# A change to a kernel

A Trainium2 kernel in raw Bass. Each change is traced through the code before it is run; then its result is given, and at the end why.

## The inputs

From the reference program:

~~~python
kernel_name = 'mk_gnn_preln_d4_gnn_r32_5a32ae'
~~~

The reference program's inputs, by name, type and shape:

~~~text
x: float32 [3125, 256]
src: int32 [50000]
dst: int32 [50000]
edge_attr_64: float32 [50000, 64]
edge_weight: float32 [50000]
L0_gnn_W_l1: float32 [256, 256]
L0_gnn_b1: float32 [256]
L0_gnn_W_r1: float32 [256, 256]
L0_gnn_W_l2: float32 [256, 256]
L0_gnn_b2: float32 [256]
L0_gnn_W_r2: float32 [256, 256]
L1_gnn_W: float32 [256, 256]
L1_gnn_b: float32 [256]
L2_gnn_W_message: float32 [320, 256]
L2_gnn_mlp_W0: float32 [256, 256]
L2_gnn_mlp_b0: float32 [256]
L2_gnn_mlp_W1: float32 [256, 256]
L2_gnn_mlp_b1: float32 [256]
L2_gnn_mlp_W2: float32 [256, 256]
L2_gnn_mlp_b2: float32 [256]
L2_gnn_ln_aggr_scale: float32 [256]
L2_gnn_ln_aggr_bias: float32 [256]
L2_gnn_ln_out_scale: float32 [256]
L2_gnn_ln_out_bias: float32 [256]
L3_gnn_W_self: float32 [256, 256]
L3_gnn_W_neigh: float32 [256, 256]
~~~

## The kernel

This version passes the check below. Parts that the changes do not touch are left out, as marked.

~~~python
from contextlib import ExitStack
import numpy as np
import concourse.bass as bass
from concourse import mybir
from concourse.alu_op_type import AluOpType as ALU
F32, F16, BF16, I32 = mybir.dt.float32, mybir.dt.float16, mybir.dt.bfloat16, mybir.dt.int32
ACT = mybir.ActivationFunctionType
AX = mybir.AxisListType
P = 128
N, D, E, DE = 3125, 256, 50000, 64
NT = -(-N // P)
NR = N - (NT - 1) * P
# ... lines 13 to 16 left out
PER = P // G
NG = NT * PER
# ... lines 19 to 22 left out
ZW = 2 * D + 2
# ... lines 24 to 26 left out
NPAIR = NT // 2
# ... lines 28 to 30 left out
CR = 2
PH_START, PH_SAGE1, PH_SAGE2, PH_GCN, PH_INTER, PH_MAXK = range(6)
LN_EPS, LN_EPS_INTER = 1e-5, 1e-6
SCALE_CONV = 8 + 1 + 5 + 5
SCALES = SCALE_CONV + 2 * 10
H_SCALE = 2048.0
SB = 5
# ... lines 38 to 42 left out
def build(nc, x, src, dst, edge_attr, edge_weight, w, out):
    ctx = ExitStack()
    with ctx:
        def sb(name, shape, dt):
            return ctx.enter_context(nc.sbuf_tensor(name, shape, dt))
        def sem(name):
            return ctx.enter_context(nc.semaphore(name))
        cnt_dram = nc.dram_tensor("cnt_blocks", (NT * P, NT * P), F16, kind="Internal").ap()
# ... lines 51 to 54 left out
        XW, ZF = NT * D, -(-NT * ZW // 16) * 8
        BLKF = NT * P
# ... lines 57 to 61 left out
        X = region(0, XW).rearrange("p (n d) -> p n d", d=D)
        R_ = region(o_r, XW).rearrange("p (n d) -> p n d", d=D)
        ZH = [region(o, NT * ZW // 2).bitcast(F16) for o in (o_z0, o_z1)]
        ZFULL = [region(o, XW) for o in (o_z0, o_z1)]
        BLK32 = [region(o_blk + b * BLKF, BLKF) for b in range(2)]
        BLK16 = [region(o_blk + b * BLKF, BLKF // 2).bitcast(F16) for b in range(2)]
# ... lines 68 to 78 left out
        late = {}
# ... lines 80 to 86 left out
        W_early = sb("W_early", [P, 2, 2, 2 * D], F32)
        b_early = sb("b_early", [P, 2, D], F32)
# ... lines 89 to 102 left out
        work = sb("work", [P, 13, D], F32)
        stage_c = [work[:, :, :].rearrange("p a d -> p (a d)")[
            :, b * BLKF // 2:(b + 1) * BLKF // 2].bitcast(F16).rearrange("p (t s) -> p t s", s=GW) for b in range(2)]
        hrow = [work[:, b, :] for b in range(2)]
        hT = [work[:, 2 + b, :] for b in range(2)]
        top_row = work[:, 4, :]
        GT = work[:, 6:8, :]
        YT = work[:, 8, :]
# ... lines 111 to 124 stand in the diff
            (scale_f[:, k, 8:9], scale_f[:, k, 9:10]) for k in range(3))
        rdeg_conv = sb("rdeg_conv", [P, NT], F32)
        rdeg = sb("rdeg", [P, NT], F32)
        stat = sb("stat", [P, 2, EB], F32)
        scan = work[0:1, 4:8, :].rearrange("o (a b) d -> o a (b d)", a=2)
# ... lines 130 to 133 left out
        ps = ctx.enter_context(nc.psum_tensor("ps", [P, 8, 512], F32))
        agg = [ps[:, b, :] for b in range(2)]
        tp = [ps[:, 2 + b, 0:D] for b in range(2)]
        mmo = [ps[:, 4 + b, :] for b in range(2)]
        mlp_ps = ps[:, 6, 0:D]
        conv_t, conv_ps = ps[:, 6, :], ps[:, 7, 0:D]
        tv = ps[:, 7, 0:D]
        tb = [ps[:, 2 + b, D:2 * D] for b in range(2)]
# ... lines 142 to 144 left out
        s_const = sem("constants_ready")
# ... lines 146 to 162 left out
        s_made = sem("sets_begun_by_pool")
        s_used = sem("onehots_used")
        s_built = sem("tile_built")
        s_taken = sem("built_counts_taken")
        s_takenW = sem("built_weights_taken")
        s_store_c = [sem(f"count_block_stored{b}") for b in range(2)]
# ... lines 169 to 173 left out
        s_x = [sem(f"x_loaded{j}") for j in range(NT // SB)]
        s_xpad = sem("x_padding_set")
        s_ones = sem("degree_ones_set")
# ... lines 177 to 182 stand in the diff
        s_tp = sem("rows_transposed")
        s_hT = sem("transpose_copied")
        s_mm = sem("rows_multiplied")
        s_z0 = sem("first_part_ready")
        s_zD = sem("rows_of_dve_ready")
        s_z2 = sem("first_norm_second_part_ready")
# ... lines 189 to 207 left out
        def wait(e, s, v):
            if not isinstance(v, int):
                e.wait_ge(s, e.snap(v))
            elif v > 0:
                e.wait_ge(s, v)
# ... lines 213 to 228 left out
        def drained(e):
            def step(ins):
                e.drain()
# ... lines 232 to 241 left out
        def one(ap, n):
            return ap[:, n:n + 1] if isinstance(n, int) else ap[:, bass.ds(n, 1)]
        def span(ap, start, width):
            return ap[:, start:start + width] if isinstance(start, int) else ap[:, bass.ds(start, width)]
        def node(ap, n):
            return ap[:, n, :] if isinstance(n, int) else ap[:, bass.ds(n, 1), :].rearrange("p a d -> p (a d)")
# ... lines 248 to 265 left out
        def walk(e, kind, c, per_edge_tile, after=None, before=None):
            _, packed = nc.values_load_multi_w_load_instructions(
                tab[0:1, c * PER:(c + 1) * PER] if isinstance(c, int) else tab[0:1, bass.ds(c * PER, PER)],
                engines=[kind], min_val=1, max_val=(ET - 1) * 512 + ET,
                skip_runtime_bounds_check_because="the table is clamped to it")
            for i in range(PER):
                lo = bounded(e.snap(packed[i] >> 9), 0, ET - 1)
                hi = bounded(e.snap(packed[i] & 511), 1, ET)
                if before:
                    before(i)
                with e.Fori(lo, hi, RING) as t:
                    k = e.snap(step_of[kind], min_val=0, max_val=1 << 20)
                    for u in range(RING):
                        per_edge_tile(k, u, t + u, i)
                    e.reg_add(step_of[kind], step_of[kind], RING)
                if after:
                    after(i)
        def one_tile_late(take, c, par):
            def after(t):
                if t:
                    take(c, par, t - 1)
                elif not isinstance(c, int):
                    take(c - 1, 1 - par, PER - 1)
            return after
        def start_walk(e, kind):
            if kind not in step_of:
                step_of[kind] = e.alloc_register("sets")
            e.reg_mov(step_of[kind], 0)
        @block.sync
        def _(sp):
# ... lines 296 to 318 left out
            for j, at in enumerate(range(0, NT, SB)):
                n = min(SB, NT - 1 - at)
                sp.dma_start(X[:, at:at + n, :], x[at * P:(at + n) * P, :].rearrange("(n p) d -> p n d", p=P)
                             ).then_inc(s_x[j], 16)
            sp.dma_start(X[0:NR, NT - 1, :], x[(NT - 1) * P:N, :]).then_inc(s_x[NT // SB - 1], 16)
# ... lines 324 to 336 left out
            def store(c, par):
                pad_edges(c)
                wait(sp, s_taken, c * PER + (PER + CR))
                sp.dma_start(cnt_dram[bass.ds(c * P, P), :].rearrange("(t d) (g s) -> (d g) t s", d=G, g=SG),
                             stage_c[par]).then_inc(s_store_c[par], 16)
                wait(sp, s_takenW, c * PER + (PER + CR))
                sp.sem_inc(s_made, 1)
                sp.dma_start(wgt_dram[bass.ds(c * P, P), :].rearrange("(t d) (g s) -> (d g) t s", d=G, g=SG),
                             stage_w[par]).then_inc(s_store_w[par], 16)
# ... lines 346 to 351 stand in the diff
                             ("mlp2", "L2_gnn_mlp_W2")):
                sp.dma_start(wk(late[name], D), w[of].rearrange("(k p) n -> p k n", p=P)).then_inc(s_wlate, 16)
            sp.dma_start(wk(late["W_msg"], D), w["L2_gnn_W_message"][0:D, :].rearrange("(k p) n -> p k n", p=P)
                         ).then_inc(s_wlate, 16)
            sp.dma_start(late["W_edge"][0:DE, :], w["L2_gnn_W_message"][D:D + DE, :]).then_inc(s_wlate, 16)
            for h, of in enumerate(("L3_gnn_W_neigh", "L3_gnn_W_self")):
                sp.dma_start(wk(late["W_maxk"], 2 * D)[:, :, h * D:(h + 1) * D],
                             w[of].rearrange("(k p) n -> p k n", p=P)).then_inc(s_wlate, 16)
            for name, of in (("b_gcn", "L1_gnn_b"), ("s_out", "L2_gnn_ln_out_scale"), ("b_out", "L2_gnn_ln_out_bias")):
                sp.dma_start(late[name], w[of].rearrange("(o n) -> o n", o=1).broadcast_to([P, D])
                             ).then_inc(s_wlate, 16)
            for par in range(2):
                uses = (NT + 1 - par) // 2
                sp.wait_ge(s_store_c[par], 16 * uses)
                sp.wait_ge(s_store_w[par], 16 * uses)
            sp.wait_ge(s_eapad, 16 * (NT + 3))
            start_walk(sp, mybir.EngineType.SP)
# ... lines 369 to 371 left out
            for i in range(5):
                def load(n, q, h, par, i=i):
                    wait(sp, s_agg, q + 1)
                    if i == 2:
                        cols = wgt_dram[:, bass.ds(n * P, P)].rearrange("(b p) s -> p b s", p=P)
                        sp.dma_start(BLK32[par].rearrange("p (b s) -> p b s", s=P), cols).then_inc(s_blk[par], 16)
                        def chunk(k, t):
                            wait(sp, s_esplit, k)
                            sp.sem_inc(s_made, 1)
                            sp.dma_start(e_raw[:, :, :], eap_dram[:, bass.ds(t, EC), :]).then_inc(s_eraw, 16)
                        edge_chunks(sp, mybir.EngineType.SP, n, chunk)
                        if not (isinstance(n, int) and n == 0):
                            store_edges(n - 1)
                    elif i > 0:
                        f = turned_dram[n] if isinstance(n, int) else \
                            turned_dram[bass.ds(n, 1)].rearrange("o p f -> (o p) f")
                        sp.dma_start(BLK16[par], f).then_inc(s_blk[par], 16)
                    else:
                        if not (isinstance(n, int) and n < 2):
                            sp.sem_inc(s_made, 1)
                            wait(sp, s_store_t[par], h * 16)
                        sp.sem_inc(s_made, 1)
                        sp.dma_start_transpose(BLK16[par].rearrange("p (b d) -> p b d", d=P),
                                               cnt_dram[bass.ds(n * P, P), :]).then_inc(s_blk[par], 16)
                    if i == 3:
                        wait(sp, s_eat, n)
                        sp.dma_start(ea_now[:, 0:DE], ea_dram[bass.ds(n * P, P), :]).then_inc(s_ean, 16)
                def keep(n, h, par):
                    wait(sp, s_blk[par], h * 16 + 16)
                    sp.sem_inc(s_made, 1)
                    dst = turned_dram[n] if isinstance(n, int) else \
# ... lines 403 to 410 stand in the diff
                        keep(j * 2 - 1, j - 1, 1)
                        load(j * 2 + 1, j * 2 + 1, j, 1)
                    keep(NT - 3, NT // 2 - 1, 0)
                    load(NT - 1, NT - 1, NT // 2, 0)
# ... lines 415 to 418 left out
                elif i == 2:
                    load(0, NT * i, None, 0)
                    tiles(sp, i, load, first=1)
                else:
                    tiles(sp, i, load)
# ... lines 424 to 426 left out
            def store_out(n, g, h, par):
                wait(sp, s_done, n + 1)
                sp.dma_start(out[bass.ds(n * P, P), :], node(X, n)).then_inc(s_out, 16)
# ... lines 430 to 432 left out
            sp.dma_start(out[(NT - 1) * P:N, :], X[0:NR, NT - 1, :]).then_inc(s_out, 16)
            sp.wait_ge(s_out, 16 * NT)
        @block.gpsimd
        def _(pool):
# ... lines 437 to 442 left out
            pool.affine_select(out=ident[:, :], in_=ident[:, :], compare_op=ALU.not_equal, fill=1.0, base=0,
                               pattern=[[-1, P]], channel_multiplier=1).then_inc(s_const, 1)
            pool.iota(iota1[:, :], pattern=[[1, GW]], base=1, channel_multiplier=0,
                      allow_small_or_imprecise_dtypes=True).then_inc(s_const, 1)
            pool.iota(off_g[:, :], pattern=[[GW, NG]], base=0, channel_multiplier=0,
                      allow_small_or_imprecise_dtypes=True).then_inc(s_const, 1)
            pool.iota(off_n[:, :], pattern=[[P, NT]], base=0, channel_multiplier=0,
                      allow_small_or_imprecise_dtypes=True).then_inc(s_const, 1)
            pool.iota(nidx[:, :], pattern=[[P, 2]], base=0, channel_multiplier=1,
                      allow_small_or_imprecise_dtypes=True).then_inc(s_const, 1)
            pool.memset(zeros[:, :], 0.0).then_inc(s_const, 1)
# ... lines 454 to 465 stand in the diff
                        chain(pool.tensor_copy(w_col[:, :], col[:, C_W2, bass.ds(t, RING)]))
                    wait(pool, s_hotS, k + (u + 1))
# ... lines 468 to 484 stand in the diff
                    pool.tensor_tensor(GT[:, (l + 1) % 2, :], GT[:, l % 2, :], YT, ALU.add).then_inc(s_g, 1)
            with pool.Fori(0, NT) as n:
                mlp_sums(n)
        @block.scalar
        def _(act):
# ... lines 490 to 495 stand in the diff
            def weigh(k, u, t, i):
                wait(act, s_hotS, k + (u + 1))
                for a, c in enumerate((C_W0, C_W1)):
# ... lines 499 to 514 stand in the diff
            def copy_transpose(g, par):
                wait(act, s_tp, g + 1 + CR)
                wait(act, s_mm, g - 1 + CR)
                act.activation(hT[par], tp[par], ACT.Relu).then_inc(s_hT, 1)
            def first_z(n, g, par, z, scale=1.0):
                wait(act, s_mm, g + 1 + CR)
                act.activation(span(z, n * ZW, D), mmo[par][:, 0:D], ACT.Copy, scale=scale).then_inc(s_z0, 1)
            def row_phase(phase, z, ln, ahead=None):
# ... lines 523 to 528 left out
                def body(n, g, h, par):
                    if ahead and not (isinstance(n, int) and n == NT - 1):
                        ahead(n + 1)
                    deviation(n + ln)
                    z(n - 1, g - 1, 1 - par)
# ... lines 534 to 547 stand in the diff
                act.activation(mean_ownT, conv_t, ACT.Copy, scale=1.0 / H_SCALE).then_inc(s_moC, 1)
            def sage1(n, g, par, half, at0, at1, at2):
                if at1:
                    copy_conv(n - 1)
                if at2:
                    copy_transpose(g - 2, par)
                    first_z(n - 2, g - 2, par, ZH[1], conv_scale)
            staggered(act, PH_SAGE1, sage1)
            def whole_z(n, g, par):
                wait(act, s_mm, g + 1 + CR)
                act.activation(span(ZFULL[0], n * D, D), mmo[par][:, 0:D], ACT.Copy).then_inc(s_z0, 1)
            row_phase(PH_SAGE2, whole_z, 1)
            act.wait_ge(s_scale, SCALES)
            start_walk(act, mybir.EngineType.Activation)
            def cast_edges(k, t):
                wait(act, s_eraw, k * 16 + 16)
                wait(act, s_eused, k)
                act.activation(e_part[:, :, 0, :], e_raw[:, :, :], ACT.Copy).then_inc(s_epart, 1)
                wait(act, s_erest, k + 1)
                act.activation(e_part[:, :, 1, :], e_raw[:, :, :], ACT.Copy).then_inc(s_epart, 1)
# ... lines 568 to 571 left out
            def inner_rows(n):
                wait(act, s_tv, n + 1)
                for k in range(2):
                    a = act.activation(GT[:, 0, k * P:(k + 1) * P], tv[:, k * P:(k + 1) * P], ACT.Identity,
                                       bias=mlp_col[:, 4, k:k + 1], scale=mlp_col[:, 3, k:k + 1])
# ... lines 577 to 583 left out
            def edge_copy(n):
                wait(act, s_eat, n + 1)
                act.activation(eaT[:, :], mlp_ps[0:DE, 0:P], ACT.Copy, scale=msg_scale[0:DE, :]).then_inc(s_eac, 1)
            def take_top(n, g, par):
                wait(act, s_mm, g + 1 + CR)
                wait(act, s_zD, g - 1 + CR)
                act.activation(keep, mmo[par][:, 0:D], ACT.Copy, scale=top_scale)
                act.activation(node(R_, n), mmo[par][:, D:2 * D], ACT.Copy).then_inc(s_z0, 1)
# ... lines 592 to 609 left out
            with act.Fori(0, (NT - 3) // 2) as j:
# ... lines 611 to 614 left out
            inter(NT + 1, g0 + NT + 1, (g0 + NT + 1) % 2, back1=False, here=False)
        @block.vector
        def _(dve):
# ... lines 618 to 624 stand in the diff
            pf = [part_f[:, a].rearrange(whole) for a in range(9)]
            dve.tensor_scalar(pi[2], Dd, 4, None, ALU.arith_shift_right).then_inc(s_prep, 1)
            dve.tensor_scalar(pi[1], Dd, G - 1, None, ALU.bitwise_and).then_inc(s_prep, 1)
            dve.tensor_scalar(pf[1], Dd, 1.0, None, ALU.add).then_inc(s_prep, 1)
# ... lines 629 to 634 left out
            for g in range(2, SG):
                chain(dve.scalar_tensor_tensor(out=pf[6], in0=S, scalar=float(GW * g), in1=pf[6], op0=ALU.is_ge,
                                               op1=ALU.add))
            chain(dve.tensor_tensor(pf[7], pf[4], pf[6], ALU.subtract))
            chain(dve.tensor_scalar(pf[7], pf[7], float(GW), 1.0, ALU.mult, ALU.add))
            chain(dve.tensor_tensor(pf[7], pf[7], S, ALU.add))
            chain(dve.tensor_scalar(pf[8], pf[3], float(SG), 1.0, ALU.mult, ALU.add))
            chain(dve.tensor_tensor(pf[8], pf[8], pf[6], ALU.add))
            for a, op in enumerate((ALU.max, ALU.min)):
                dve.tensor_reduce(stat[:, a, :], part_f[:, 4], AX.X, op).then_inc(s_prep, 1)
            assert chain.v + 2 == PREP_ROWS, (chain.v, PREP_ROWS)
            for a in range(4):
                dve.wait_ge(s_prep_pe, EB * (a + 1))
                dve.tensor_copy(col[:, a, :], ps[:, a, :]).then_inc(s_prep, 1)
# ... lines 649 to 666 left out
            assert chain.v == PREP_SCAN
            dve.wait_ge(s_prep_pe, PE_TABLES + 1)
            for nb in range(2):
                first, end, both = (tab_f[:, 4 * nb + k:4 * nb + k + 1] for k in range(3))
                chain(dve.tensor_scalar(count_scratch, ps[:, 0, 0:ET], nidx[:, nb:nb + 1], None, ALU.is_lt))
                chain(dve.tensor_reduce(first, count_scratch, AX.X, ALU.add))
                chain(dve.tensor_scalar(count_scratch, ps[:, 1, 0:ET], nidx[:, nb:nb + 1], None, ALU.is_le))
                chain(dve.tensor_reduce(end, count_scratch, AX.X, ALU.add))
                chain(dve.tensor_scalar(first, first, float(ET - 1), None, ALU.min))
                chain(dve.scalar_tensor_tensor(out=end, in0=first, scalar=1.0, in1=end, op0=ALU.add, op1=ALU.max))
                chain(dve.scalar_tensor_tensor(out=both, in0=first, scalar=512.0, in1=end, op0=ALU.mult,
                                               op1=ALU.add))
            dve.wait_ge(s_prep_pe, PE_TABLES + 2)
# ... lines 680 to 686 stand in the diff
            def hot_and_take(c, half, par):
                def hot(k, u, t, i):
                    wait(dve, s_used, k + (u + 1))
                    n = c * PER + i
                    dve.tensor_scalar(part_of(u, O_S, P), iota1[:, 0:P], one(col[:, C_S, :], t), None,
# ... lines 692 to 706 stand in the diff
            def scaled(rows_, into, k):
                wait(dve, s_std, k + 1)
                chain(dve.reciprocal(rs, sd))
                return dve.tensor_scalar(into, rows_, mv[:, 0:1], rs, ALU.subtract, ALU.mult)
            def norm(rows_, into, k):
                chain(dve.bn_stats(bn, rows_))
                spread()
                dve.drain()
                return scaled(rows_, into, k)
            def hrow_free(g):
                wait(dve, s_tp, g - 1 + CR)
            def second_part(n, g, par, scale):
                wait(dve, s_z0, g + 1 + CR)
                return dve.scalar_tensor_tensor(out=span(ZH[1], n * ZW + D, D), in0=mmo[par][:, 0:D], scalar=scale,
                                                in1=span(ZH[1], n * ZW, D), op0=ALU.mult, op1=ALU.subtract)
            def agg_read(q):
                wait(dve, s_agg, q + 1 + CR)
            def agg_done():
                dve.sem_inc(s_aggfree, 1)
            def sage_post(n, g, par):
                second_part(n, g, par, conv_scale)
                dve.tensor_tensor(node(R_, n), mmo[par][:, D:2 * D], b_early[:, 1, :], ALU.add).then_inc(s_zD, 1)
# ... lines 729 to 742 left out
            step = Chain(dve, s_scale)
            def largest(k, at, W):
                c = scale_f[:, k]
                step(dve.tensor_reduce(c[:, 0:2], W, AX.X, ALU.max))
                step(dve.tensor_reduce(c[:, 2:4], W, AX.X, ALU.min))
                step(dve.scalar_tensor_tensor(out=c[:, 0:2], in0=c[:, 2:4], scalar=-1.0, in1=c[:, 0:2],
                                              op0=ALU.mult, op1=ALU.max))
                step(dve.tensor_reduce(c[:, at:at + 1], c[:, 0:2], AX.X, ALU.max))
            def across(k, many, pe_steps):
                dve.wait_ge(s_scale_pe, pe_steps)
                step(dve.tensor_reduce(scale_f[0:1, k, 10:10 + many],
                                       ps[0:1, 7, 0:many * P].rearrange("p (m c) -> p m c", c=P), AX.X, ALU.max))
                dve.wait_ge(s_scale_pe, pe_steps + 1)
            def powers(k, t):
                c, i = scale_f[:, k], scale_i[:, k]
                step(dve.tensor_scalar(c[:, 6:7], t, 1e-30, None, ALU.max))
                step(dve.tensor_scalar(i[:, 7:8], i[:, 6:7], 23, None, ALU.arith_shift_right))
# ... lines 760 to 804 stand in the diff
                chain(dve.tensor_scalar(one(rdeg, n), a[:, D:D + 1], 1.0, None, ALU.max))
                chain(dve.reciprocal(one(rdeg, n), one(rdeg, n)))
                wait(dve, s_moT, n)
                dve.tensor_scalar(mean_own[:, 0:D], a[:, 0:D], one(rdeg, n), None, ALU.mult)
                chain(dve.tensor_copy(mean_own[:, D:2 * D], node(R_, n)).then_inc(s_mo, 1))
                agg_done()
            def convolved(n, g, par):
                wait(dve, s_conv, n + 1)
# ... lines 813 to 818 stand in the diff
                    convolved(n - 1, g - 1, 1 - par)
                if at2:
                    sage_post(n - 2, g - 2, par)
            staggered(dve, PH_SAGE1, sage1)
            chain(dve.tensor_scalar(rdeg_conv[:, :], rdeg[:, :], conv_back, None, ALU.mult))
            def pre_sage2(n, g, par):
                agg_read(g - NT)
                hrow_free(g)
                chain(dve.scalar_tensor_tensor(out=urow, in0=agg[1 - par][:, 0:D], scalar=one(rdeg_conv, n),
                                               in1=node(R_, n), op0=ALU.mult, op1=ALU.add))
                agg_done()
                chain(dve.tensor_tensor(node(X, n), node(X, n), urow, ALU.add))
                norm(node(X, n), hrow[par], n + 1).then_inc(s_row, 1)
            def post_sage2(n, g, par):
                wait(dve, s_z0, g + 1 + CR)
                dve.sem_inc(s_zD, 1)
# ... lines 835 to 853 left out
            def post_gcn(n, g, par):
                second_part(n, g, par, msg_scale).then_inc(s_zD, 1)
            start_walk(dve, mybir.EngineType.DVE)
            def split_edges(c):
                def chunk(k, t):
                    wait(dve, s_eused, k)
                    chain(dve.tensor_scalar(e_key[:, :], col[:, C_T, bass.ds(t, EC)], one(off_n, c), None,
                                            ALU.subtract))
                    dve.tensor_tensor(e_hot[:, :, :], iota1[:, 0:P].rearrange("p (o d) -> p o d", o=1
                                                                              ).broadcast_to([P, EC, P]),
                                      e_key[:, :].rearrange("p (t o) -> p t o", o=1).broadcast_to([P, EC, P]),
                                      ALU.is_equal).then_inc(s_ehot, 1)
                    wait(dve, s_epart, k * 2 + 1)
                    dve.tensor_tensor(e_raw[:, :, :], e_raw[:, :, :], e_part[:, :, 0, :], ALU.subtract
                                      ).then_inc(s_erest, 1)
                    wait(dve, s_epart, k * 2 + 2)
                    dve.tensor_tensor(e_part[:, :, 2, :], e_raw[:, :, :], e_part[:, :, 1, :], ALU.subtract
                                      ).then_inc(s_esplit, 1)
# ... lines 872 to 893 left out
            def outer_and_top(n, g, par, outer=True, top=True):
# ... lines 895 to 900 left out
                if top:
                    wait(dve, s_z0, g - 1 + CR)
# ... lines 903 to 907 left out
                dve.drain()
# ... lines 909 to 912 left out
                dve.drain()
# ... lines 914 to 917 left out
                dve.drain()
                if top:
                    strike(cand)
                dve.drain()
# ... lines 922 to 925 left out
                dve.drain()
# ... lines 927 to 930 left out
                dve.drain()
# ... lines 932 to 935 left out
                dve.drain()
# ... lines 937 to 940 left out
                dve.drain()
# ... lines 942 to 946 left out
                dve.drain()
# ... lines 948 to 951 left out
                dve.drain()
                if top:
                    dve.tensor_tensor(span(ZH[0], (n - 2) * ZW + D, D), top_row, span(ZH[0], (n - 2) * ZW, D),
                                      ALU.subtract).then_inc(s_zD, 1)
# ... lines 956 to 964 left out
            with dve.Fori(0, (NT - 3) // 2) as j:
# ... lines 966 to 970 left out
            chain(dve.tensor_scalar(rdeg[:, :], rdeg[:, :], top_back, None, ALU.mult))
            def last(n, g, h, par):
                agg_read(g - NT)
                chain(dve.scalar_tensor_tensor(out=urow, in0=agg[1 - par][:, 0:D], scalar=one(rdeg, n),
                                               in1=node(R_, n), op0=ALU.mult, op1=ALU.add))
                agg_done()
                chain(dve.tensor_tensor(node(X, n), node(X, n), urow, ALU.add).then_inc(s_done, 1))
            tiles(dve, PH_MAXK, last)
        @block.tensor
        def _(pe):
            pe.sem_inc(s_used, RING)
# ... lines 982 to 988 stand in the diff
                    pe.transpose(ps[:, a % 4, c * P:(c + 1) * P], from_[:, c, :], ident[:, :]).then_inc(s_prep_pe, 1)
            for a, from_ in enumerate((part_f[:, 1], rows[:, 2], part_f[:, 8], part_f[:, 7])):
                transpose_rows_of(a, from_)
            for a in range(2):
                for c in range(EB):
                    m = pe.matmul(ps[0:1, 4 + a, c * P:(c + 1) * P], stat[:, a, c:c + 1], ident[:, :],
# ... lines 995 to 997 left out
            for k in range(2):
                m = pe.matmul(ps[:, k, 0:ET], ones_row[0:1, :], scan[0:1, k, 0:ET], start=True, stop=True)
            m.then_inc(s_prep_pe, 1)
            pe.wait_ge(s_prep, PREP_STEPS - 1)
            for k, t in enumerate((2, 6)):
                m = pe.matmul(ps[0:1, 2, k * P:(k + 1) * P], tab_f[:, t:t + 1], ident[:, :], start=True, stop=True,
# ... lines 1004 to 1010 left out
            with pe.Fori(0, NT) as c:
                def begin(i):
                    wait(pe, s_taken, c * PER + (i - 1 + CR))
                    wait(pe, s_takenW, c * PER + (i - 1 + CR))
                    clear(cnt_ps[i % 2])
                    clear(wgt_ps[i % 2])
                def add(k, u, t, i):
# ... lines 1018 to 1027 left out
                def end(i):
                    pe.matmul(cnt_ps[i % 2][:, 501:502], zeros[:, :], zeros[:, 0:1], start=False, stop=True,
                              skip_group_check=True).then_inc(s_built, 1)
                walk(pe, mybir.EngineType.PE, c, add, before=begin, after=end)
            pe.wait_ge(s_taken, NG + CR)
            pe.wait_ge(s_takenW, NG + CR)
            def transpose_rows(g, par):
                wait(pe, s_row, g + 1)
                wait(pe, s_hT, g - 1 + CR)
# ... lines 1037 to 1039 left out
            def multiply(g, par, W):
                wait(pe, s_hT, g + 1 + CR)
                wait(pe, s_z0, g - 1 + CR)
                wait(pe, s_zD, g - 1 + CR)
# ... lines 1044 to 1049 left out
            def aggregate(i, n, q, h, par, b0, b1):
                if b0 == 0:
                    wait(pe, s_blk[par], h * 16 + 16)
                    wait(pe, s_aggfree, q - 1 + CR)
# ... lines 1054 to 1066 left out
            def z_ready(phase):
                for s in (s_z0, s_zD):
                    pe.wait_ge(s, NT * (phase + 1) + CR)
            def edge_walk(n):
                wait(pe, s_etaken, n)
                pe.matmul(ps[:, 6, 0:1], zeros[:, :], zeros[:, 0:1], start=True, stop=True, skip_group_check=True)
                def chunk(k, t):
                    wait(pe, s_ehot, k + 1)
                    wait(pe, s_esplit, k + 1)
                    for j in range(EC):
                        m = pe.matmul(e_ps, e_hot[:, j, :], e_part[:, j, :, :].rearrange("p a f -> p (a f)"),
                                      start=False, stop=True, skip_group_check=True)
                    m.then_inc(s_eused, 1)
# ... lines 1080 to 1108 left out
            def conv_multiply(n):
                wait(pe, s_moC, n + 1)
                wait(pe, s_row, n + NT)
                for k in range(4):
                    m = pe.matmul(conv_ps, mean_ownT[:, k * P:(k + 1) * P],
                                  W_early[:, 0, k % 2, k // 2 * D:(k // 2 + 1) * D], start=(k == 0), stop=(k == 3))
                m.then_inc(s_conv, 1)
            def sage1(n, g, par, half, at0, at1, at2):
                cuts = [0, 9, 14, 17, 21, NT]
                steps = [lambda: conv_transpose(n - 1) if at1 else None,
                         lambda: conv_multiply(n - 1) if at1 else None,
                         lambda: transpose_rows(g - 2, par) if at2 else None,
                         lambda: multiply(g - 2, par, W_early[:, 1]) if at2 else None,
                         lambda: None]
                for k, step in enumerate(steps):
# ... lines 1124 to 1129 stand in the diff
                    m = pe.matmul(ps[0:1, 7, j * P:(j + 1) * P], scale_f[:, k, c:c + 1], ident[:, :],
                                  start=True, stop=True, skip_group_check=True)
                m.then_inc(s_scale_pe, 1)
# ... lines 1133 to 1139 stand in the diff
            staggered(pe, PH_SAGE1, sage1)
            pe.wait_ge(s_wlate, 16 * 11)
            row_layer(1, wk(late["W_gcn"], D), 19, 23)
            spread_largest(SCALE_CONV + 4, 1, (4,))
            spread_largest(SCALE_CONV + 14, 2, (4,))
            start_walk(pe, mybir.EngineType.PE)
            row_layer(2, wk(late["W_msg"], D), 12, 18, beside=edge_walk)
# ... lines 1147 to 1149 left out
            maxk_w = wk(late["W_maxk"], 2 * D)
# ... lines 1151 to 1153 left out
            def edges_add(n, par):
                wait(pe, s_eac, n + 1)
                pe.matmul(agg[par][:, 0:D], eaT[:, :], late["W_edge"][0:DE, :], start=False, stop=False,
# ... lines 1157 to 1162 left out
            def mlp_layer(n, l):
# ... lines 1164 to 1167 left out
                W = wk(late[f"mlp{l}"], D)
# ... lines 1169 to 1222 left out
~~~

## The check

Each version is built for the chip and then run in the instruction-level simulator with its race detector on. The run must end, and the outputs must be finite and agree with the reference within bounds. A version can fail by a data race, a semaphore race, a deadlock, NaN or inf, wrong values, a read of memory that it has not written, or a refusal by the build. The simulator fills memory that was never written with NaN and refuses most reads of bytes that still belong to an earlier tile. The race detector takes semaphore waits and drains, with what follows from them, as order. Queue order serves between TensorE's matmuls and transposes, except in the row-tile case below; on another engine it does not order a compute instruction's write after an earlier compute instruction's read, whatever the distance. It also counts as data races, when nothing orders them, two engines on one PSUM bank and 32-partition quadrant, reads included; two matmuls from different row tiles of one tiling mode into one bank and quadrant; and two Pool instructions in which different Q7 cores both read or both write the same 16 partitions, the cores being counted from each operand's start partition. A wait on an engine's compute instruction covers its earlier compute instructions. Most reads of SBUF or PSUM bytes last written under another tensor's name are refused, padding included.

## Change 1, to the kernel above

~~~diff
--- before.py
+++ after.py
@@ -111,14 +111,12 @@
         urow = work[:, 9, :]
         inner_row, keep, cand = (work[:, k, :] for k in (10, 11, 12))
         count_scratch = work[:, 8:10, :].rearrange("p a d -> p (a d)")[:, 0:ET]
-        bn_all = work[:, 0, 0:6 * NT].rearrange("p (n s) -> p n s", s=6)
-        mv_all = work[:, 1, 0:2 * NT].rearrange("p (n s) -> p n s", s=2)
-        sd_all, rs_all = (work[:, k, 0:NT] for k in (3, 4))
         mean_own = work[:, 6:8, :].rearrange("p a d -> p (a d)")
         mean_ownT = work[:, 10:12, :].rearrange("p a d -> p (a d)")
         small = sb("small", [P, 32], F32)
         bn, mv, sd, rs, eps_outer, eps_inner, mx8 = (small[:, 0:6], small[:, 6:8], small[:, 9:10], small[:, 10:11],
                                                      small[:, 11:12], small[:, 12:13], small[:, 16:24])
+        eps_first = small[:, 8:9]
         scale_f = sb("scale", [P, 3, 12], F32)
         scale_i = scale_f[:, :, :].bitcast(I32)
         (conv_scale, conv_back), (top_scale, top_back), (msg_scale, msg_back) = (
@@ -177,6 +175,10 @@
         s_blk = [sem(f"block_loaded{b}") for b in range(2)]
         s_agg = sem("aggregated")
         s_aggfree = sem("aggregate_read")
+        s_var0 = sem("first_variance_ready")
+        s_std0 = sem("first_deviation_ready")
+        s_scale0 = sem("first_scale_ready")
+        s_norm0 = sem("first_norm_ready")
         s_var = sem("variance_ready")
         s_std = sem("deviation_ready")
         s_row = sem("rows_normalised")
@@ -346,6 +348,10 @@
             with sp.Fori(0, NPAIR) as j:
                 for c in range(2):
                     store(j * 2 + c, c)
+            for n in range(2):
+                sp.wait_ge(s_store_c[n], 16)
+                sp.dma_start_transpose(BLK16[n].rearrange("p (b d) -> p b d", d=P),
+                                       cnt_dram[n * P:(n + 1) * P, :]).then_inc(s_blk[n], 16)
             store(NT - 1, 0)
             sp.wait_ge(s_built, NG)
             for name, of in (("W_gcn", "L1_gnn_W"), ("mlp0", "L2_gnn_mlp_W0"), ("mlp1", "L2_gnn_mlp_W1"),
@@ -403,8 +409,6 @@
                         turned_dram[bass.ds(n, 1)].rearrange("o p f -> (o p) f")
                     sp.dma_start(dst, BLK16[par]).then_inc(s_store_t[par], 16)
                 if i == 0:
-                    load(0, 0, 0, 0)
-                    load(1, 1, 0, 1)
                     with sp.Fori(1, NT // 2) as j:
                         keep(j * 2 - 2, j - 1, 0)
                         load(j * 2, j * 2, j, 0)
@@ -454,12 +458,28 @@
             pool.memset(ea_now[:, :], 0.0)
             pool.memset(eps_outer, LN_EPS).then_inc(s_const, 1)
             pool.memset(eps_inner, LN_EPS_INTER).then_inc(s_const, 1)
+            pool.memset(eps_first, LN_EPS / H_SCALE ** 2).then_inc(s_const, 1)
             pool.memset(ones_row[:, :], 1.0).then_inc(s_const, 1)
             pool.wait_ge(s_prep, PREP_STEPS)
             pool.wait_ge(s_prep_pe, PE_TABLES + 2)
             pool.memset(X[:, NT - 1, :], 0.0).then_inc(s_xpad, 1)
             start_walk(pool, mybir.EngineType.Pool)
-            with pool.Fori(0, NT) as c:
+            pool.memset(ZH[0].rearrange("p (n k) -> p n k", k=ZW)[:, :, 2 * D:2 * D + 2], 1.0).then_inc(s_ones, 1)
+            def first_norm(n, step):
+                if step == 0:
+                    wait(pool, s_scale0, n + 1)
+                    pool.sem_inc(s_made, 1)
+                row, op, by = ((node(X, n), ALU.subtract, mv[:, 0:1]), (node(R_, n), ALU.mult, rs))[step]
+                pool.drain()
+                m = pool.tensor_tensor(node(R_, n), row, by.broadcast_to([P, D]), op)
+                if step == 1:
+                    m.then_inc(s_norm0, 1)
+            def second(n):
+                wait(pool, s_z0, n + 1 + CR)
+                pool.sem_inc(s_made, 1)
+                pool.tensor_tensor(span(ZH[0], n * ZW + D, D), node(R_, n), span(ZH[0], n * ZW, D), ALU.subtract
+                                   ).then_inc(s_z2, 1)
+            def weigh_and_norm(c):
                 def weigh_last(k, u, t, i):
                     if u == 0:
                         pool.drain()
@@ -468,17 +488,20 @@
                     pool.sem_inc(s_made, 1)
                     pool.tensor_scalar(part_of(u, O_SW + 2 * P, P), part_of(u, O_S, P), w_col[:, u:u + 1], 1.0,
                                        ALU.mult, ALU.mult).then_inc(s_hotP, 1)
-                walk(pool, mybir.EngineType.Pool, c, weigh_last)
-            pool.wait_ge(s_built, NG)
-            pool.memset(ZH[0].rearrange("p (n k) -> p n k", k=ZW)[:, :, 2 * D:2 * D + 2], 1.0).then_inc(s_ones, 1)
-            def second(n):
-                wait(pool, s_z0, n + 1 + CR)
-                pool.sem_inc(s_made, 1)
-                pool.tensor_tensor(span(ZH[0], n * ZW + D, D), node(R_, n), span(ZH[0], n * ZW, D), ALU.subtract
-                                   ).then_inc(s_z2, 1)
-            with pool.Fori(0, NT // SB) as j:
-                for c in range(SB):
-                    second(j * SB + c)
+                def after(t):
+                    if not isinstance(c, int) and t == 4:
+                        second(c - 2)
+                    if not (isinstance(c, int) and c == 0) and t in (5, 6):
+                        first_norm(c - 1, t - 5)
+                walk(pool, mybir.EngineType.Pool, c, weigh_last, after=after)
+            weigh_and_norm(0)
+            weigh_and_norm(1)
+            with pool.Fori(2, NT) as c:
+                weigh_and_norm(c)
+            second(NT - 2)
+            for k in range(2):
+                first_norm(NT - 1, k)
+            second(NT - 1)
             def mlp_sums(n):
                 for l in range(3):
                     wait(pool, s_y, n * 3 + (l + 1))
@@ -490,6 +513,7 @@
             act.sem_inc(s_hT, CR + NT)
             act.sem_inc(s_z0, CR)
             act.sem_inc(s_taken, CR)
+            act.sem_inc(s_std, 1)
             def take(c, par, t):
                 wait(act, s_built, c * PER + (t + 1))
                 act.activation(stage_c[par][:, t, :], cnt_ps[t % 2][:, 0:GW], ACT.Copy).then_inc(s_taken, 1)
@@ -499,16 +523,35 @@
                     m = act.activation(part_of(u, O_SW + a * P, P), part_of(u, O_S, P), ACT.Copy,
                                        scale=one(col[:, c, :], t))
                 m.then_inc(s_hotA, 1)
+            def first_deviation(n):
+                wait(act, s_var0, n + 1)
+                act.activation(sd, mv[:, 1:2], ACT.Sqrt, bias=eps_first, scale=1.0 / H_SCALE ** 2).then_inc(s_std0, 1)
+            def first_high(n):
+                wait(act, s_zD, n + 1 + CR)
+                act.activation(span(ZH[0], n * ZW, D), node(R_, n), ACT.Copy).then_inc(s_z0, 1)
             def chunk(c, half, par):
+                late = one_tile_late(take, c, par)
+                def after(t):
+                    late(t)
+                    if not (isinstance(c, int) and c == 0) and t == 4:
+                        first_deviation(c - 1)
+                    if not (isinstance(c, int) and c < 2) and t == 2:
+                        first_high(c - 2)
                 wait(act, s_store_c[par], half * 16)
-                walk(act, mybir.EngineType.Activation, c, weigh, after=one_tile_late(take, c, par))
+                walk(act, mybir.EngineType.Activation, c, weigh, after=after)
+            act.wait_ge(s_const, 10)
             act.wait_ge(s_prep, PREP_STEPS)
             start_walk(act, mybir.EngineType.Activation)
             chunk(0, 0, 0)
-            with act.Fori(0, NPAIR) as j:
+            chunk(1, 0, 1)
+            chunk(2, 1, 0)
+            with act.Fori(1, NPAIR) as j:
                 chunk(j * 2 + 1, j, 1)
                 chunk(j * 2 + 2, j + 1, 0)
             take(NT - 1, 0, PER - 1)
+            first_deviation(NT - 1)
+            first_high(NT - 2)
+            first_high(NT - 1)
             def deviation(k, eps=eps_outer):
                 wait(act, s_var, k + 1)
                 act.activation(sd, mv[:, 1:2], ACT.Sqrt, bias=eps).then_inc(s_std, 1)
@@ -534,14 +577,6 @@
                     copy_transpose(g, par)
                 tiles(act, phase, body, first=1, peel=1 if ahead else 0)
                 z(NT - 1, g0 + NT - 1, (g0 + NT - 1) % 2)
-            act.wait_ge(s_const, 9)
-            act.wait_ge(s_var, 1)
-            act.activation(sd_all, mv_all[:, :, 1], ACT.Sqrt, bias=eps_outer).then_inc(s_std, 1)
-            with act.Fori(0, NT // SB) as j:
-                for c in range(SB):
-                    n = j * SB + c
-                    wait(act, s_zD, n + 1 + CR)
-                    act.activation(span(ZH[0], n * ZW, D), node(R_, n), ACT.Copy).then_inc(s_z0, 1)
             def copy_conv(n):
                 wait(act, s_moT, n + 1)
                 wait(act, s_conv, n)
@@ -618,7 +653,7 @@
             chain = Chain(dve, s_prep)
             dve.wait_ge(s_rows, 16 * 3 * (EB + 1))
             dve.wait_ge(s_pad, 3)
-            dve.wait_ge(s_const, 9)
+            dve.wait_ge(s_const, 10)
             whole = "p c e -> p (c e)"
             S, Dd = rows_i[:, 0].rearrange(whole), rows_i[:, 1].rearrange(whole)
             pi = [part_i[:, a].rearrange(whole) for a in range(3)]
@@ -680,7 +715,20 @@
             chain(dve.tensor_copy(tab[0:1, :], ps[0:1, 2, 0:2 * P]))
             assert chain.v == PREP_STEPS
             dve.sem_inc(s_takenW, CR)
+            dve.sem_inc(s_zD, CR)
+            dve.sem_inc(s_var, 1)
             start_walk(dve, mybir.EngineType.DVE)
+            def first_stats(n):
+                dve.bn_stats(bn, node(X, n))
+                dve.drain()
+            def first_variance(n):
+                dve.bn_aggr(mv, bn).then_inc(s_var0, 1)
+            def first_scale(n):
+                wait(dve, s_std0, n + 1)
+                dve.reciprocal(rs, sd).then_inc(s_scale0, 1)
+            def first_relu(n):
+                wait(dve, s_norm0, n + 1)
+                dve.tensor_scalar(node(R_, n), node(R_, n), 0.0, None, ALU.max).then_inc(s_zD, 1)
             def take(c, par, t):
                 wait(dve, s_built, c * PER + (t + 1))
                 dve.tensor_copy(stage_w[par][:, t, :], wgt_ps[t % 2][:, 0:GW]).then_inc(s_takenW, 1)
@@ -692,15 +740,35 @@
                                       ALU.is_equal).then_inc(s_hotS, 1)
                     dve.tensor_scalar(part_of(u, O_Q, GW), iota1[:, :], one(off_g, n), one(col[:, C_Q, :], t),
                                       ALU.add, ALU.is_equal).then_inc(s_hotQ, 1)
+                late = one_tile_late(take, c, par)
+                def after(t):
+                    late(t)
+                    if not (isinstance(c, int) and c < 2) and t == 0:
+                        first_relu(c - 2)
+                    if not (isinstance(c, int) and c == 0):
+                        if t == 2:
+                            first_stats(c - 1)
+                        if t == 3:
+                            first_variance(c - 1)
+                        if t == 5:
+                            first_scale(c - 1)
                 wait(dve, s_store_w[par], half * 16)
-                walk(dve, mybir.EngineType.DVE, c, hot, after=one_tile_late(take, c, par))
+                walk(dve, mybir.EngineType.DVE, c, hot, after=after)
             hot_and_take(0, 0, 0)
-            with dve.Fori(0, NPAIR) as j:
+            for j in range(NT // SB):
+                dve.wait_ge(s_x[j], 16 * (1 + (j == NT // SB - 1)))
+            hot_and_take(1, 0, 1)
+            hot_and_take(2, 1, 0)
+            with dve.Fori(1, NPAIR) as j:
                 hot_and_take(j * 2 + 1, j, 1)
                 hot_and_take(j * 2 + 2, j + 1, 0)
             take(NT - 1, 0, PER - 1)
+            first_relu(NT - 2)
+            first_stats(NT - 1)
+            first_variance(NT - 1)
+            first_scale(NT - 1)
+            first_relu(NT - 1)
             chain = drained(dve)
-            dve.sem_inc(s_zD, CR)
             dve.sem_inc(s_aggfree, CR)
             def spread():
                 dve.bn_aggr(mv, bn).then_inc(s_var, 1)
@@ -760,45 +828,25 @@
                 step(dve.tensor_scalar(i[:, 8:9], i[:, 7:8], -1.0, 260.0, ALU.mult, ALU.add))
                 step(dve.tensor_scalar(i[:, 9:10], i[:, 7:8], -6.0, None, ALU.add))
                 step(dve.tensor_scalar(i[:, 8:10], i[:, 8:10], 23, None, ALU.logical_shift_left))
-            largest(0, 4, W_early[:, 0])
-            largest(0, 5, W_early[:, 1, :, 0:D])
-            bias_c = scale_f[:, 0]
-            across(0, 2, 1)
-            step(dve.tensor_reduce(bias_c[:, 0:1], b_early[:, 0, :], AX.X, ALU.max))
-            step(dve.tensor_reduce(bias_c[:, 1:2], b_early[:, 0, :], AX.X, ALU.min))
-            step(dve.scalar_tensor_tensor(out=bias_c[:, 0:1], in0=bias_c[:, 1:2], scalar=-1.0, in1=bias_c[:, 0:1],
-                                          op0=ALU.mult, op1=ALU.max))
-            step(dve.scalar_tensor_tensor(out=bias_c[:, 0:1], in0=ps[:, 7, 2 * P:2 * P + 1], scalar=2.0 * D,
-                                          in1=bias_c[:, 0:1], op0=ALU.mult, op1=ALU.add))
-            step(dve.tensor_tensor(bias_c[:, 0:1], ps[:, 7, 2 * P + 1:2 * P + 2], bias_c[:, 0:1], ALU.mult))
-            powers(0, bias_c[:, 0:1])
-            assert step.v == SCALE_CONV
+            def convolution_scale():
+                largest(0, 4, W_early[:, 0])
+                largest(0, 5, W_early[:, 1, :, 0:D])
+                bias_c = scale_f[:, 0]
+                across(0, 2, 1)
+                step(dve.tensor_reduce(bias_c[:, 0:1], b_early[:, 0, :], AX.X, ALU.max))
+                step(dve.tensor_reduce(bias_c[:, 1:2], b_early[:, 0, :], AX.X, ALU.min))
+                step(dve.scalar_tensor_tensor(out=bias_c[:, 0:1], in0=bias_c[:, 1:2], scalar=-1.0, in1=bias_c[:, 0:1],
+                                              op0=ALU.mult, op1=ALU.max))
+                step(dve.scalar_tensor_tensor(out=bias_c[:, 0:1], in0=ps[:, 7, 2 * P:2 * P + 1], scalar=2.0 * D,
+                                              in1=bias_c[:, 0:1], op0=ALU.mult, op1=ALU.add))
+                step(dve.tensor_tensor(bias_c[:, 0:1], ps[:, 7, 2 * P + 1:2 * P + 2], bias_c[:, 0:1], ALU.mult))
+                powers(0, bias_c[:, 0:1])
+                assert step.v == SCALE_CONV
             dve.wait_ge(s_built, NG)
             for par in range(2):
                 for s in (s_store_c, s_store_w):
                     dve.wait_ge(s[par], 16 * ((NT + 1 - par) // 2))
-            for j in range(NT // SB):
-                dve.wait_ge(s_x[j], 16 * (1 + (j == NT // SB - 1)))
-                for n in range(j * SB, (j + 1) * SB):
-                    dve.bn_stats(bn_all[:, n, :], X[:, n, :])
-            dve.drain()
-            for n in range(NT):
-                m = dve.bn_aggr(mv_all[:, n, :], bn_all[:, n, :])
-            m.then_inc(s_var, 1)
-            dve.drain()
-            dve.wait_ge(s_std, 1)
-            chain(dve.reciprocal(rs_all, sd_all))
-            with dve.Fori(0, NT // SB) as j:
-                for c in range(SB):
-                    n = j * SB + c
-                    dve.tensor_scalar(node(R_, n), node(X, n), one(mv_all.rearrange("p n s -> p (n s)"), n * 2),
-                                      one(rs_all, n), ALU.subtract, ALU.mult)
-                dve.drain()
-                for c in range(SB):
-                    n = j * SB + c
-                    dve.tensor_scalar(node(R_, n), node(R_, n), 0.0, H_SCALE, ALU.max, ALU.mult).then_inc(s_zD, 1)
             dve.sem_inc(s_row, NT)
-            dve.drain()
             def mean_and_own(n, g, par):
                 agg_read(g - NT)
                 a = agg[1 - par]
@@ -813,6 +861,8 @@
                 hrow_free(g)
                 dve.tensor_tensor(hrow[par], conv_ps, b_early[:, 0, :], ALU.add).then_inc(s_row, 1)
             def sage1(n, g, par, half, at0, at1, at2):
+                if isinstance(n, int) and n == 0:
+                    convolution_scale()
                 if at0:
                     mean_and_own(n, g, par)
                 if at1:
@@ -982,7 +1032,7 @@
             pe.sem_inc(s_tp, CR + NT)
             pe.sem_inc(s_mm, CR + NT)
             pe.sem_inc(s_agg, CR)
-            pe.wait_ge(s_const, 9)
+            pe.wait_ge(s_const, 10)
             pe.wait_ge(s_prep, PREP_ROWS)
             def transpose_rows_of(a, from_):
                 for c in range(EB):
@@ -1124,6 +1174,8 @@
                     if at0:
                         aggregate(0, n, n, half, 1 - par, cuts[k], cuts[k + 1])
                     step()
+                if isinstance(n, int) and n == 0:
+                    spread_largest(8, 0, (4, 5))
             def spread_largest(steps, k, cols):
                 pe.wait_ge(s_scale, steps)
                 for j, c in enumerate(cols):
@@ -1133,7 +1185,6 @@
                 pe.wait_ge(s_scale, steps + 1)
                 pe.matmul(ps[:, 7, 2 * P:2 * P + len(cols)], ones_row[0:1, :], scale_f[0:1, k, 10:10 + len(cols)],
                           start=True, stop=True, skip_group_check=True).then_inc(s_scale_pe, 1)
-            spread_largest(8, 0, (4, 5))
             z_ready(0)
             pe.wait_ge(s_z2, NT)
             pe.wait_ge(s_ones, 1)
~~~

### Trace

1. The diff, hunk by hunk.
 - `bn_all`, `mv_all`, `sd_all`, `rs_all` (views of `work`) go; `eps_first = small[:, 8:9]` comes.
 - Semaphores `s_var0`, `s_std0`, `s_scale0`, `s_norm0` are new.
 - SP: two transposing loads into `BLK16[0..1]` move ahead of `store(NT - 1, 0)`; `load(0...)` and `load(1...)` leave phase 0.
 - Pool: `eps_first` memset (tenth `s_const`); the `ZH[0]` ones memset moves earlier; `first_norm` and `second` run inside the walk; chunks 0 and 1 are peeled.
 - ACT: `s_std` seeded with 1; `first_deviation` and `first_high` run inside the walk; chunks 0, 1, 2 are called with Python integers and the loop starts at 1; the old whole-array block goes.
 - DVE: `s_zD` and `s_var` seeded early; `first_stats`, `first_variance`, `first_scale`, `first_relu` run inside the walk; chunks 0, 1, 2 are peeled; the convolution scale moves into `sage1` at n = 0.
 - PE: `s_const` count 10; `spread_largest(8, 0, (4, 5))` moves into `sage1` at n = 0.

2. Sizes. N = 3125 gives NT = 25. `arith_shift_right 4` beside `G - 1` gives G = 16, so PER = 8 and NG = 200. A stage holds 3200 F16 per partition, 8 rows of GW = 400. NPAIR = 12. The peeled chunks 0, 1, 2 plus j = 1..11 (chunks 3 to 24) cover all 25.

3. Do single `bn`, `mv`, `sd`, `rs` cells survive reuse? In chunk c, DVE runs `first_relu(c - 2)` at t = 0, waiting for `s_norm0` >= c - 1. That increment comes from Pool's step 1, which follows step 0 (the reader of `mv`) across a `pool.drain()`. Only afterwards do t = 2 and t = 3 rewrite `bn` and `mv`. The earlier `bn_aggr` read of `bn` precedes `reciprocal`, whose `s_scale0` Pool awaited, so the chain returns to DVE through `s_norm0`. `sd` is rewritten after `s_var0`, which covers the earlier reciprocal on DVE. `rs` is rewritten after the same `s_norm0`. Reuse is ordered.

4. Is the rescaling right? sqrt(var / H² + eps / H²) is std / H, so its reciprocal carries H_SCALE, and the relu needs no further factor. `first_norm` step 0 writes R_ and step 1 reads it after a `drain`. Values agree.

5. Semaphore seeds. Old `s_std` received 1 from the whole-array Sqrt and `s_var` 1 from the last `bn_aggr`; the `sem_inc` lines reproduce both. `s_const` gains one memset, and every visible wait of 9 becomes 10. `s_blk[0]` and `s_blk[1]` still get 16 each before `keep(0...)`. These counts hold.

6. What does peeling chunks 1 and 2 do to helpers that test `isinstance(c, int)`? The unchanged `one_tile_late` reads:
 `if t: take(c, par, t - 1)`
 `elif not isinstance(c, int): take(c - 1, 1 - par, PER - 1)`.
 Before the change only chunk 0 was an integer; chunks 1 to 24 had loop expressions, so t = 0 of each took tile 7 of the previous chunk. After it, `chunk(1, 0, 1)` and `chunk(2, 1, 0)` pass c = 1 and c = 2 as integers. At t = 0 both branches are false and no take is emitted. The new `after` calls `late(t)` and adds no take. Tile 7 of chunk 0 and tile 7 of chunk 1 are therefore never taken, on ACT or on DVE (`hot_and_take(1, 0, 1)`, `hot_and_take(2, 1, 0)`).

7. Follow `s_taken`, seeded with CR = 2.
 - Chunk 0: takes t = 0..6, value 9.
 - PE `begin(0)` of chunk 1 needs 8 + 0 - 1 + 2 = 9: met.
 - `begin(1)` of chunk 1 needs 10. That comes from `take(1, 1, 0)`, which ACT issues after its walk of tile 1; it waits for `s_built` >= 9, the end of tile 0 of chunk 1. Where tile 1 needs no more sets than the ring holds, this proceeds; otherwise PE already waits here for ACT while ACT waits for sets. RING's value is left out, so this place is only possible.
 - If no later tile of chunk 1 stops PE in the same way, chunk 1 finishes with 7 more takes: value 16.
 - `begin(0)` of chunk 2 needs 16 + 0 - 1 + 2 = 17. The value is 16.

8. Can anything supply the seventeenth? The next take on ACT is `take(2, 0, 0)`, in `after(1)` of chunk 2. Its wait is `s_built` >= 16 + 0 + 1 = 17. `s_built` stands at 16, one per finished tile, and the seventeenth comes only from PE's `end(0)` of chunk 2, which lies behind `begin(0)`. PE waits for ACT, and ACT for PE. The DVE side is identical: `s_takenW` is seeded with CR, short by the same two takes, and `begin` waits for it too. No other printed line increments `s_taken` or `s_takenW`. The cycle closes whatever RING is.

9. What happens before that? SP's `store(0, 0)` waits for `s_taken` >= 0 + 8 + 2 = 10. The eighth real take is tile 0 of chunk 1, so the store goes with `stage_c[0][:, 7, :]` unfilled: F16 elements 2800 to 3199, floats 1400 to 1599 of `work`, in rows 5 and 6. Printed earlier writers there are at most `scan` on partition 0, so the DMA copies unwritten bytes into `cnt_dram`. This is a second symptom of the same omission. Those counts reach arithmetic only in the aggregation, long after the stop. Whether the copy itself is refused depends on how strictly a DMA's source is checked.

10. Remaining places. SP's early transposes wait for `s_store_c[n]` >= 16, so block n's store has landed; the Trainium skill's DMA page says the full count of 16 means all data landed. Pool's use of `second(c - 2)` only for non-integer c is right, since its loop starts at 2 and the tail issues `second(23)` and `second(24)`. The region offsets deciding whether R_ or BLK16 overlaps build-time storage are left out.

11. Weighing. The missing takes stop PE at `begin(0)` of chunk 2, and ACT and DVE no later than the following take, on every schedule. The unfilled stage row is copied earlier but should show only if a DMA read of NaN fill is itself refused. The forecast is a hang, with an unwritten read as the lesser alternative.

Verdict before the run: it deadlocks (chance of passing: 3 in 100).

### Result

The version read memory that it had not written, or went out of bounds.

~~~text
RuntimeError: Attempt to read data for sbuf tensor work (id: 24) accessed memory that's partially uninitialized
~~~

## Trying a fix

Steps 6 and 9 found it: `work` holds `stage_c`, and `store(0, 0)` copies row 7 unfilled, since the peeled integer chunks skip the late take. The repair must emit it for every chunk but 0; `one_tile_late` serves ACT and DVE alike, so one line mends both.

~~~diff
--- before.py
+++ after.py
@@ -287,5 +287,5 @@
                 if t:
                     take(c, par, t - 1)
-                elif not isinstance(c, int):
+                elif not (isinstance(c, int) and c == 0):
                     take(c - 1, 1 - par, PER - 1)
             return after
~~~

Chunk 1 now takes tile 7 of chunk 0, and chunk 2 that of chunk 1, before either block is stored. `s_taken` and `s_takenW` again reach NG + CR, so the cycle of steps 7 and 8 opens as well. The single statistics cells and the new waits follow in order. The risk left is a second fault hidden so far: `R_`, `ZH[0]` or `BLK16` written during the build may overlap storage whose offsets are left out. A pass is likelier. Chance of passing: 80 in 100.

The patched version passed the check.

The run confirms the repair: with both late takes back, the check passes, though the patched version was not run on a chip. The patch cures the fault. It restores the takes that the peeled chunks lost, on ACT and DVE alike, adds no other order and gives up no part of the change. The forecast's storage overlap was a guess at left-out offsets; the check met no such fault. The printed lines show no other place to mend.

## Why change 1 failed

The check itself names a read of memory never written as a failure, and a DMA's source is no exception. Before the change only chunk 0 had an integer index, so `elif not isinstance(c, int):` left out no take that was needed.

A chip would be harmed by the code's own counts (not run): undefined bytes enter `cnt_dram`, then the semaphore cycle stops the engines.

The trace in hindsight. Steps 6 to 8 found the missing takes and counted them correctly. The error is the ranking in steps 9 and 11. Step 9 saw that the store goes "with `stage_c[0][:, 7, :]` unfilled", yet left open whether the copy is refused, and step 11 said it "should show only if a DMA read of NaN fill is itself refused". The check as printed fails "a read of memory that it has not written", so that question was not open, and the forecast of a hang was wrong. Step 11's "on every schedule" is also too strong, since step 7 allows an earlier stop.

The order was on the page. `store(0, 0)` needs `s_taken` at 10, reached by the first take of chunk 1, while the hang at `begin(0)` of chunk 2 needs 17 and finds 16. So the store's threshold is seven counts below the one that is never met. Only the possible stop at `begin(1)` of chunk 1, noted in step 7, could come before it, and the message indicates that this stop did not occur.

To carry over. When loop trips are peeled into Python integers, recheck every helper that branches on `isinstance(c, int)` for the trips that change type. When a dropped step leaves both an unfilled buffer and a short semaphore, compare the counts that release the buffer's reader and the stuck wait: where both wait on one semaphore and nothing else holds the reader, a count that is reached lets the unwritten read happen whether or not the larger one is ever met.
